# A change to a kernel

A Trainium2 kernel in raw Bass. Each change is traced through the code before it is run; then its result is given, and at the end why.

## The inputs

From the reference program:

~~~python
kernel_name = 'mk_adj_ffn_d1_adj_r2_6334aa'
_drawn_inputs = setup_inputs
def setup_inputs(seed: int=0):
    np.random.seed(seed)
    _w = jnp.asarray
    def _rec_inputs():
        import jax
        import jax.numpy as jnp
        _gk = jax.random.key(seed)
        x = -0.0002422 + 1 * jax.random.normal(jax.random.fold_in(_gk, 1), (32, 256, 512), jnp.float32)
        _w = (1.0 + jnp.arange(256, dtype=jnp.float32)) ** (-0.5)
        _w = _w / _w.mean()
        _pij = jnp.clip(0.03125 * _w[:, None] * _w[None, :], 0.0, 1.0)
        _a = jax.random.uniform(jax.random.fold_in(_gk, 2), (32, 256, 256)) < _pij
        adj = _a.astype(jnp.int32)
        return (x, adj)
    x, adj = _rec_inputs()
    def _L0_gnn_setup():
        import jax, jax.numpy as jnp
        import numpy as np
        IN_DIM = 512
        OUT_DIM = 512
        BATCH = 128
        NUM_OBJS = 100
        key = jax.random.key(seed)
        k1, k2, k3, k4, k5 = jax.random.split(key, 5)
        stdv = 1.0 / np.sqrt(OUT_DIM)
        feature = jax.random.normal(k1, (BATCH, NUM_OBJS, IN_DIM), dtype=jnp.float32)
        graph = jax.random.randint(k2, (BATCH, NUM_OBJS, NUM_OBJS), 0, 2, dtype=jnp.int32)
        weight = jax.random.uniform(k3, (IN_DIM, OUT_DIM), dtype=jnp.float32, minval=-stdv, maxval=stdv)
        wq = jax.random.uniform(k4, (IN_DIM, OUT_DIM), dtype=jnp.float32, minval=-stdv, maxval=stdv)
        wk = jax.random.uniform(k5, (IN_DIM, OUT_DIM), dtype=jnp.float32, minval=-stdv, maxval=stdv)
        return {'feature': feature, 'graph': graph, 'weight': weight, 'wq': wq, 'wk': wk}
    _L0_gnn_all = _L0_gnn_setup()
    _L0_gnn_in = {k: v for k, v in _L0_gnn_all.items() if k in ('weight', 'wq', 'wk')}
    del _L0_gnn_all
    def _L0_ffn_setup():
        import jax, jax.numpy as jnp
        import numpy as np
        CAPACITY_FACTOR = 0.5
        NUM_HEADS = 16
        key = jax.random.key(seed)
        ks = jax.random.split(key, 6)
        B, N, D = (4, 2048, 512)
        s = 1.0 / np.sqrt(D)
        return {'token_inputs': jax.random.normal(ks[0], (B, N, D), jnp.float32), 'Wg': jax.random.normal(ks[1], (D, 1), jnp.float32) * s, 'Wq': jax.random.normal(ks[2], (D, D), jnp.float32) * s, 'Wk': jax.random.normal(ks[3], (D, D), jnp.float32) * s, 'Wv': jax.random.normal(ks[4], (D, D), jnp.float32) * s, 'Wo': jax.random.normal(ks[5], (D, D), jnp.float32) * s}
    _L0_ffn_all = _L0_ffn_setup()
    _L0_ffn_in = {k: v for k, v in _L0_ffn_all.items() if k in ('Wg', 'Wq', 'Wk', 'Wv', 'Wo')}
    del _L0_ffn_all
    return {'x': x, 'adj': adj, 'L0_gnn_weight': _L0_gnn_in['weight'], 'L0_gnn_wq': _L0_gnn_in['wq'], 'L0_gnn_wk': _L0_gnn_in['wk'], 'L0_ffn_Wg': _L0_ffn_in['Wg'], 'L0_ffn_Wq': _L0_ffn_in['Wq'], 'L0_ffn_Wk': _L0_ffn_in['Wk'], 'L0_ffn_Wv': _L0_ffn_in['Wv'], 'L0_ffn_Wo': _L0_ffn_in['Wo']}
def setup_inputs(seed=0):
    import zlib
    import numpy as np
    out = dict(_drawn_inputs(seed))
    spreads = {}
    factors = {}
    for name, (base, spread) in spreads.items():
        noise = np.random.default_rng([zlib.crc32(name.encode()), seed]).standard_normal(out[name].shape)
        drawn = base * np.exp(spread * noise) if base else spread * noise
        out[name] = jnp.asarray(drawn.astype(out[name].dtype))
    for name, factor in factors.items():
        out[name] = (out[name] * factor).astype(out[name].dtype)
    return out
~~~

## The kernel

This version passes the check below. Parts that the changes do not touch are left out, as marked.

~~~python
import math
from contextlib import ExitStack
import concourse.bass as bass
from concourse import mybir
def gnn_then_routed_attention(nc, x, adj_t, gnn_w, gnn_wq_t, gnn_wk_t, gate_w, wq, wk, wv, wo, out):
    fp32, fp16, i32 = mybir.dt.float32, mybir.dt.float16, mybir.dt.int32
    ALU, ACT, AX = mybir.AluOpType, mybir.ActivationFunctionType, mybir.AxisListType
    BATCHES, TOKENS, DIM = x.shape
    P = 128
    TC = TOKENS // P
    KC = DIM // P
    PICKED = TOKENS // 2
    HEADS = 16
    DH = DIM // HEADS
    GROUPS = P // DH
    EPS = 1e-5
    TINY = 2.0 ** -126
    FOLD = 2.0 ** -15
    assert PICKED == P and TC == 2 and KC == 4 and GROUPS == KC
    ctx = ExitStack()
    with ctx:
        def sb(name, shape, dt=fp32):
            return ctx.enter_context(nc.sbuf_tensor(name, shape, dt))
        def sem(name):
            return ctx.enter_context(nc.semaphore(name))
        def pair(name, shape):
            return [sb(f"{name}_hi", shape, fp16), sb(f"{name}_lo", shape, fp16)]
        NW = 7
        W_SLOTS = 5
        w_raw = sb("w_raw", [P, W_SLOTS, KC * DIM])
        w_split = [pair(f"w{i}", [P, KC, DIM]) for i in range(NW)]
        gnn_qk = pair("gnn_qk", [P, KC, DIM])
        w_max = sb("w_max", [P, NW])
        w_top = sb("w_top", [3, 4])
        w_diag = sb("w_diag", [3, 4, 3])
        w_bound = sb("w_bound", [P, NW])
        w_pow = sb("w_pow", [P, NW])
        w_rec = sb("w_rec", [P, NW])
        w_scale = sb("w_scale", [P, NW])
        unscale = sb("unscale", [P, 8])
        unscale_alpha = unscale[:, 1:2]
# ... lines 42 to 95 left out
        banks = [ctx.enter_context(nc.psum_tensor(f"bank{i}", [P, DIM], fp32)) for i in range(8)]
        S, B = banks[:4], banks[4:]
# ... lines 98 to 122 left out
        w_rec_ready = sem("w_rec_ready")
        w_scale_ready = sem("w_scale_ready")
        w_hi_ready = sem("w_hi_ready")
        w_lo_ready = sem("w_lo_ready")
        w1_hi_ready = sem("w1_hi_ready")
        w_scaled_ready = sem("w_scaled_ready")
        w_low_by_pool = sem("w_low_by_pool")
        qk_psum = sem("qk_psum")
        qk_hi_ready = sem("qk_hi_ready")
# ... lines 132 to 204 left out
        gate_row_loaded = sem("gate_row_loaded")
        w_loaded = [sem(f"w{i}_loaded") for i in range(NW)]
        x_loaded = [sem(f"x_loaded{i}") for i in range(2)]
        adj_loaded = [sem(f"adj_loaded{i}") for i in range(2)]
        out_stored = [sem(f"out_stored{i}") for i in range(2)]
        WGROUPS = [(0, 2), (2, 3), (3, 6), (6, NW)]
# ... lines 211 to 213 left out
        def periods(engine, period):
            period(0, 0, 0, gnn=True, attn=False, tail=False, nxt=True)
            period(1, 0, 1, gnn=True, attn=True, tail=False, nxt=True)
            with engine.Fori(1, BATCHES // 2 - 1) as half:
                period(half * 2, half, 0, gnn=True, attn=True, tail=True, nxt=True)
                period(half * 2 + 1, half, 1, gnn=True, attn=True, tail=True, nxt=True)
            end = BATCHES // 2
            period(BATCHES - 2, end - 1, 0, gnn=True, attn=True, tail=True, nxt=True)
            period(BATCHES - 1, end - 1, 1, gnn=True, attn=True, tail=True, nxt=False)
            period(BATCHES, end, 0, gnn=False, attn=True, tail=True, nxt=False)
            period(BATCHES + 1, end, 1, gnn=False, attn=False, tail=True, nxt=False)
        def first(t):
            return isinstance(t, int) and t == 0
        def second(t):
            return isinstance(t, int) and t == 1
        def slot(half, par, back):
            return (par - back) % 2, half + (par - back) // 2
        block = ctx.enter_context(nc.Block())
        @block.sync
        def _(sp):
            def load_x(b, buf):
                sp.dma_start(x_in[buf][:, :, :], x_view[b]).then_inc(x_loaded[buf], 16)
            def load_adj(b, buf):
                sp.dma_start(adj_in[buf][:, :, :], adj_view[b]).then_inc(adj_loaded[buf], 16)
            def load_w(i, w):
                sp.dma_start(w_raw[:, i % W_SLOTS, :].rearrange("p (k n) -> p k n", k=KC),
                             w.rearrange("(k p) n -> p k n", p=P)).then_inc(w_loaded[i], 16)
            load_w(0, gnn_wq_t)
            load_w(1, gnn_wk_t)
            load_x(0, 0)
            load_adj(0, 0)
            load_w(2, gnn_w)
            load_x(1, 1)
            load_adj(1, 1)
            sp.dma_start(gate_row[:, :], gate_w.partition_broadcast(P)).then_inc(gate_row_loaded, 16)
            for i, w in ((3, wq), (4, wk), (5, wv), (6, wo)):
                if i >= W_SLOTS:
                    sp.wait_ge(w_lo_ready, i - W_SLOTS + 1)
                load_w(i, w)
            def period(t, half, par, gnn, attn, tail, nxt):
                if nxt and attn:
                    sp.wait_ge(x_mid_ready, (t - 1) * TC + TC)
                    load_x(t + 1, slot(half, par, -1)[0])
                if tail:
                    sp.wait_ge(out_ready, (t - 2) * TC + TC)
                    buf = slot(half, par, 2)[0]
                    sp.dma_start(out_view[t - 2], x_mid[buf][:, :, :]).then_inc(out_stored[buf], 16)
                if gnn and not (isinstance(t, int) and t + 2 >= BATCHES):
                    sp.wait_ge(al_masked_ready, t + 1)
                    load_adj(t + 2, slot(half, par, -2)[0])
            periods(sp, period)
            for buf in range(2):
                sp.wait_ge(out_stored[buf], 16 * (BATCHES // 2))
        @block.gpsimd
        def _(pool):
            pool.memset(half_neg[:, :], -0.5).then_inc(consts_zeroed, 1)
            pool.memset(eps[:, :], EPS).then_inc(consts_zeroed, 1)
            pool.memset(ident[:, :], 0.0).then_inc(consts_zeroed, 1)
            pool.memset(ident16[:, :], 0.0).then_inc(consts_zeroed, 1)
            pool.memset(tie[:, :, :], 0.0).then_inc(consts_zeroed, 1)
            pool.memset(v[1][:, :, :], 0.0).then_inc(consts_zeroed, 1)
            pool.memset(v[0][:, :, :], 1.0).then_inc(consts_zeroed, 1)
            pool.wait_ge(consts_zeroed, 7)
            for m in (ident, ident16):
                pool.affine_select(out=m[:, :], in_=m[:, :], compare_op=ALU.not_equal, fill=1.0, base=0,
                                   pattern=[[-1, P]], channel_multiplier=1).then_inc(consts_ready, 1)
            pool.memset(ones[:, :], 1.0).then_inc(consts_ready, 1)
            pool.iota(rank_row[:, :], pattern=[[1, P]], base=0, channel_multiplier=0,
                      allow_small_or_imprecise_dtypes=True).then_inc(consts_ready, 1)
            pool.affine_select(out=tie[:, :, :], in_=tie[:, :, :], compare_op=ALU.is_ge, fill=-TINY, base=0,
                               pattern=[[-P, TC], [1, TOKENS]], channel_multiplier=-1)\
                .then_inc(consts_ready, 1)
            def inverse_std(n, b, moments_ready, var_ready, rstd_ready):
                pool.wait_ge(moments_ready, b * TC + TC)
                pool.tensor_tensor(var_eps[n][:, :], moments[n][:, :, 1], eps[:, :], ALU.add)\
                    .then_inc(var_ready, 1)
                pool.wait_ge(var_ready, b + 1)
                pool.tensor_tensor(rstd[n][:, :], var_eps[n][:, :], half_neg[:, :], ALU.pow)\
                    .then_inc(rstd_ready, 1)
            def weight_low(i):
                pool.wait_ge(w_hi_ready, i + 1)
                pool.tensor_tensor(w_split[i][1][:, :, :].rearrange("p k n -> p (k n)"), w_raw[:, i % W_SLOTS, :],
                                   w_split[i][0][:, :, :].rearrange("p k n -> p (k n)"), ALU.subtract)\
                    .then_inc(w_low_by_pool, 1)
            inverse_std(0, 0, moments1_ready, var1_ready, rstd1_ready)
            weight_low(2)
            def period(t, half, par, gnn, attn, tail, nxt):
                if attn:
                    inverse_std(1, t - 1, moments2_ready, var2_ready, rstd2_ready)
                    for c in range(TC):
                        pool.wait_ge(xn2_hi_ready, (t - 1) * TC + c + 1)
                        pool.tensor_tensor(xn2_s[1][:, c, :], xn2[:, c, :], xn2_s[0][:, c, :], ALU.subtract)\
                            .then_inc(xn2_lo_ready, 1)
                if second(t):
                    weight_low(4)
                if nxt:
                    inverse_std(0, t + 1, moments1_ready, var1_ready, rstd1_ready)
                if second(t):
                    weight_low(5)
                    weight_low(6)
            periods(pool, period)
        @block.scalar
        def _(act):
            def high(dst, src, psum_sem, count, done, scale=1.0):
                act.wait_ge(psum_sem, count)
                act.activation(dst, src, ACT.Copy, scale=scale).then_inc(done, 1)
            def weight_high(i, k0, k1):
                act.activation(w_split[i][0][:, k0:k1, :].rearrange("p k n -> p (k n)"),
                               w_raw[:, i % W_SLOTS, k0 * DIM:k1 * DIM],
                               ACT.Copy, scale=w_scale[:, i:i + 1]).then_inc(w_hi_ready, 1)
            def scale_weight(i, g):
                act.wait_ge(w_scale_ready, g + 1)
                act.activation(w_raw[:, i % W_SLOTS, :], w_raw[:, i % W_SLOTS, :], ACT.Copy,
                               scale=w_scale[:, i:i + 1]).then_inc(w_scaled_ready, 1)
            def scaled_weight_high(i):
                act.wait_ge(w_scaled_ready, max(1, i - 2))
                act.activation(w_split[i][0][:, :, :].rearrange("p k n -> p (k n)"), w_raw[:, i % W_SLOTS, :],
                               ACT.Copy).then_inc(w_hi_ready, 1)
            def gnn_qk_high(k):
                high(gnn_qk[0][:, k, :], S[k][:, :], qk_psum, k + 1, qk_hi_ready, scale=FOLD)
            act.wait_ge(w_scale_ready, 1)
            weight_high(0, 0, KC // 2)
            weight_high(0, KC // 2, KC)
            gnn_qk_high(0)
            for i in range(2):
                high(xn_t[0][0][:, 2 * i:2 * i + 2, :].rearrange("p k n -> p (k n)"), ps_xt[i][:, :],
                     xt_psum, i + 1, xt_hi_ready)
            for k in range(1, KC):
                gnn_qk_high(k)
            scale_weight(2, 1)
            scaled_weight_high(2)
            def period(t, half, par, gnn, attn, tail, nxt):
                g, a, f = t, t - 1, t - 2
                if tail:
                    high(o_t[0][:, :, :].rearrange("p k n -> p (k n)"), ps_ot[:, :], ot_psum, f + 1, ot_hi_ready)
                def xqk_high(i):
                    high(xqk_t[0][:, 2 * i:2 * i + 2, :].rearrange("p k n -> p (k n)"), ps_xqk[i][:, :],
                         xqk_psum, g * 2 + i + 1, xqk_hi_ready)
                if gnn:
                    xqk_high(0)
                if second(t):
                    scale_weight(4, 2)
                    xqk_high(1)
                if attn:
                    for c in range(TC):
                        act.wait_ge(xn2_ready, a * TC + c + 1)
                        act.activation(xn2_s[0][:, c, :], xn2[:, c, :], ACT.Copy).then_inc(xn2_hi_ready, 1)
                    act.wait_ge(z_ready, a * TC + TC)
                    act.activation(z_exp[:, :], z[:, :], ACT.Exp, scale=-1.0).then_inc(z_exp_ready, 1)
                if second(t):
                    scaled_weight_high(4)
                if tail:
                    high(proj[0][:, :], ps_proj[:, :], proj_psum, f + 1, proj_hi_ready, scale=FOLD)
                if gnn and not second(t):
                    xqk_high(1)
                if attn:
                    if tail:
                        act.wait_ge(out_psum, f * TC + TC)
                    high(pick_t[:, :], ps_pick_t, pick_psum, a + 1, pick_t_ready)
                    high(sel_t[0][:, :, :].rearrange("p k n -> p (k n)"), ps_sel[0][:, :],
                         sel_psum, a * 2 + 1, sel_hi_ready)
                if second(t):
                    scale_weight(5, 2)
                    scaled_weight_high(5)
                if attn:
                    high(q_t[0][:, :, :].rearrange("p k n -> p (k n)"), ps_q[:, :], q_psum, a + 1, q_hi_ready)
                    high(k_t[0][:, :, :].rearrange("p k n -> p (k n)"), ps_k[:, :], k_psum, a + 1, k_hi_ready)
                if nxt:
                    for i in range(2):
                        high(xn_t[1 - par][0][:, 2 * i:2 * i + 2, :].rearrange("p k n -> p (k n)"), ps_xt[i][:, :],
                             xt_psum, (g + 1) * 2 + i + 1, xt_hi_ready)
                if gnn:
                    act.wait_ge(al_bias_ready, g + 1)
                    for c in range(TC):
                        act.activation(al_exp[:, c, :], al_relu[:, c, :], ACT.Exp, bias=al_bias[:, c:c + 1],
                                       scale=unscale_alpha, accum_out=al_sum[:, c:c + 1]).then_inc(al_exp_ready, 1)
                def exponentials(i):
                    act.wait_ge(s_bias_ready, a * GROUPS + i + 1)
                    for j in range(KC):
                        h = 4 * i + j
                        last = act.activation(e[:, i, j, :], ps_scores[i][:, j * P:j * P + P], ACT.Exp,
                                              bias=s_bias[:, h:h + 1], scale=unscale_scores)
                    last.then_inc(e_ready, 1)
                def y_high(c):
                    high(y[0][:, c, :], ps_y[c][:, :], y_psum, g * TC + c + 1, y_hi_ready)
                if attn:
                    exponentials(0)
                    exponentials(1)
                    high(v[0][:, :, 0:DH], ps_v[:, :].rearrange("p (h d) -> p h d", d=DH),
                         v_psum, a + 1, v_hi_ready)
                    exponentials(2)
                if gnn:
                    y_high(0)
                if second(t):
                    scale_weight(6, 3)
                    scaled_weight_high(6)
                if attn:
                    exponentials(3)
                if gnn:
                    y_high(1)
                if first(t):
                    act.wait_ge(w_scale_ready, 3)
                    weight_high(3, 0, KC)
                if attn:
                    for i in range(GROUPS):
                        high(e_t[0][:, i, :, :].rearrange("p k n -> p (k n)"), ps_et[i][:, :],
                             et_psum, a * GROUPS + i + 1, et_hi_ready)
            periods(act, period)
        @block.vector
        def _(dve):
            def low(dst, src, hi, hi_sem, count, done, scale=None):
                dve.wait_ge(hi_sem, count)
                if scale is None:
                    ins = dve.tensor_tensor(dst, src, hi, ALU.subtract)
                else:
                    ins = dve.scalar_tensor_tensor(out=dst, in0=src, scalar=scale, in1=hi,
                                                   op0=ALU.mult, op1=ALU.subtract)
                ins.then_inc(done, 1)
            def weight_maximum(i):
                dve.wait_ge(w_loaded[i], 16)
                dve.tensor_reduce(w_max[:, i:i + 1], w_raw[:, i % W_SLOTS, :], AX.X, ALU.max,
                                  apply_absolute_value=True).then_inc(w_max_ready, 1)
            def weight_tops(g):
                lo, up = WGROUPS[g]
                n = up - lo
                dve.wait_ge(w_top_psum, g + 1)
                dve.tensor_reduce(w_top[0:n, g:g + 1], ps_bound[g][0:n, 0:P], AX.X, ALU.max)\
                    .then_inc(w_top_ready, 1)
                dve.wait_ge(w_top_ready, g + 1)
                dve.tensor_scalar(w_diag[0:n, g, 0:n], ident[0:n, 0:n], w_top[0:n, g:g + 1], None, ALU.mult)\
                    .then_inc(w_diag_ready, 1)
            def weight_scales(g):
                lo, up = WGROUPS[g]
                n = up - lo
                dve.wait_ge(w_bound_psum, g + 1)
                dve.tensor_scalar(w_bound[:, lo:up], ps_bound[g][:, P:P + n], 1e-30, None, ALU.max)\
                    .then_inc(w_bound_ready, 1)
                dve.wait_ge(w_bound_ready, g + 1)
                dve.tensor_scalar(w_pow[:, lo:up].bitcast(i32), w_bound[:, lo:up].bitcast(i32), 0x7F800000, None,
                                  ALU.bitwise_and).then_inc(w_pow_ready, 1)
                dve.wait_ge(w_pow_ready, g + 1)
                dve.reciprocal(w_rec[:, lo:up], w_pow[:, lo:up]).then_inc(w_rec_ready, 1)
                dve.wait_ge(w_rec_ready, g + 1)
                dve.tensor_scalar(w_scale[:, lo:up], w_rec[:, lo:up], 32.0, None, ALU.mult)\
                    .then_inc(w_scale_ready, 1)
            def weight_low(i, hi_sem, count, k0=0, k1=KC):
                low(w_split[i][1][:, k0:k1, :].rearrange("p k n -> p (k n)"),
                    w_raw[:, i % W_SLOTS, k0 * DIM:k1 * DIM],
                    w_split[i][0][:, k0:k1, :].rearrange("p k n -> p (k n)"), hi_sem, count, w_lo_ready,
                    scale=w_scale[:, i:i + 1])
            def gnn_qk_low(k):
                low(gnn_qk[1][:, k, :], S[k][:, :], gnn_qk[0][:, k, :], qk_hi_ready, k + 1, qk_lo_ready, scale=FOLD)
            def statistics_of(n, c, src, stats_ready):
                dve.bn_stats(stats[n][:, c, :], src[:, c, :]).then_inc(stats_ready, 1)
            def moments_of(n, moments_ready):
                dve.drain()
                for c in range(TC):
                    dve.bn_aggr(moments[n][:, c, :], stats[n][:, c, :]).then_inc(moments_ready, 1)
            def normalise(n, dst, src, b, rstd_ready, done):
                dve.wait_ge(rstd_ready, b + 1)
                for c in range(TC):
                    dve.tensor_scalar(dst[:, c, :], src[:, c, :], moments[n][:, c, 0:1], rstd[n][:, c:c + 1],
                                      ALU.subtract, ALU.mult).then_inc(done, 1)
            def xt_low(b, buf):
                for i in range(2):
                    low(xn_t[buf][1][:, 2 * i:2 * i + 2, :].rearrange("p k n -> p (k n)"), ps_xt[i][:, :],
                        xn_t[buf][0][:, 2 * i:2 * i + 2, :].rearrange("p k n -> p (k n)"),
                        xt_hi_ready, b * 2 + i + 1, xt_lo_ready)
            dve.wait_ge(consts_ready, 5)
            weight_maximum(0)
            weight_maximum(1)
            weight_tops(0)
            weight_scales(0)
            dve.wait_ge(w_scale_ready, 1)
            for k in range(0, KC, 2):
                dve.tensor_scalar(w_split[1][0][:, k:k + 2, :].rearrange("p k n -> p (k n)"),
                                  w_raw[:, 1, k * DIM:(k + 2) * DIM],
                                  w_scale[:, 1:2], None, ALU.mult).then_inc(w1_hi_ready, 1)
            dve.scalar_tensor_tensor(out=unscale[:, 1:2], in0=w_pow[:, 0:1], scalar=1.0 / (1024.0 * FOLD),
                                     in1=w_pow[:, 1:2], op0=ALU.mult, op1=ALU.mult).then_inc(unscale_ready, 1)
# ... lines 494 to 496 left out
            moments_of(0, moments1_ready)
            weight_low(0, w_hi_ready, 2)
            weight_low(1, w1_hi_ready, 2)
            normalise(0, xn, x_in[0], 0, rstd1_ready, xn_ready)
            weight_maximum(2)
# ... lines 502 to 505 left out
            for k in range(1, KC):
                gnn_qk_low(k)
            dve.wait_ge(w_scale_ready, 2)
            dve.tensor_scalar(unscale[:, 2:3], w_pow[:, 2:3], 1.0 / 32.0, None, ALU.mult).then_inc(unscale_ready, 1)
            weight_maximum(3)
            def period(t, half, par, gnn, attn, tail, nxt):
# ... lines 512 to 536 left out
                if attn:
# ... lines 538 to 540 left out
                    moments_of(1, moments2_ready)
                if second(t):
                    weight_low(3, w_hi_ready, 4, 0, KC // 2)
                if tail:
                    low(o_t[1][:, :, :].rearrange("p k n -> p (k n)"), ps_ot[:, :],
# ... lines 546 to 553 left out
                def xqk_low(i):
                    low(xqk_t[1][:, 2 * i:2 * i + 2, :].rearrange("p k n -> p (k n)"), ps_xqk[i][:, :],
                        xqk_t[0][:, 2 * i:2 * i + 2, :].rearrange("p k n -> p (k n)"),
                        xqk_hi_ready, g * 2 + i + 1, xqk_lo_ready)
                if gnn:
                    xqk_low(0)
                if second(t):
                    xqk_low(1)
                if attn:
# ... lines 563 to 571 left out
                if tail:
                    low(proj[1][:, :], ps_proj[:, :], proj[0][:, :], proj_hi_ready, f + 1, proj_lo_ready, scale=FOLD)
                if gnn and not second(t):
                    xqk_low(1)
                if attn:
                    dve.wait_ge(z_exp_ready, a + 1)
                    dve.tensor_scalar(z_den[:, :], z_exp[:, :], 1.0, None, ALU.add).then_inc(z_den_ready, 1)
                    if second(t):
                        weight_low(3, w_hi_ready, 4, KC // 2, KC)
                    dve.wait_ge(sel_psum, a * 2 + 2)
                    dve.tensor_copy(sel_t[1][:, :, :].rearrange("p k n -> p (k n)"), ps_sel[1][:, :])\
                        .then_inc(sel_lo_ready, 1)
                    dve.wait_ge(z_den_ready, a + 1)
                    dve.reciprocal(gate[:, :], z_den[:, :]).then_inc(gate_ready, 1)
                def output_gate():
                    dve.wait_ge(gate_ready, a + 1)
                    dve.tensor_scalar(gate_out[buf_a][:, :], gate[:, :], unscale_out, None, ALU.mult)\
                        .then_inc(gate_out_ready, 1)
                if attn and not second(t):
                    output_gate()
                if tail:
                    for c in range(TC):
                        dve.wait_ge(out_psum, f * TC + c + 1)
                        dve.scalar_tensor_tensor(out=x_mid[buf_f][:, c, :], in0=ps_out[c][:, :],
                                                 scalar=gate_out[buf_f][:, c:c + 1], in1=x_mid[buf_f][:, c, :],
                                                 op0=ALU.mult, op1=ALU.add).then_inc(out_ready, 1)
                if nxt:
                    buf_n, half_n = slot(half, par, -1)
                    dve.wait_ge(x_loaded[buf_n], half_n * 16 + 16)
                    for c in range(TC):
                        statistics_of(0, c, x_in[buf_n], stats1_ready)
                    moments_of(0, moments1_ready)
                    normalise(0, xn, x_in[buf_n], g + 1, rstd1_ready, xn_ready)
                if first(t):
                    xt_low(g + 1, 1 - par)
                if attn:
                    low(q_t[1][:, :, :].rearrange("p k n -> p (k n)"), ps_q[:, :],
                        q_t[0][:, :, :].rearrange("p k n -> p (k n)"), q_hi_ready, a + 1, q_lo_ready)
                    if second(t):
                        weight_maximum(6)
                    low(k_t[1][:, :, :].rearrange("p k n -> p (k n)"), ps_k[:, :],
                        k_t[0][:, :, :].rearrange("p k n -> p (k n)"), k_hi_ready, a + 1, k_lo_ready)
                if gnn:
                    dve.wait_ge(alpha_psum, g + 1)
                    dve.wait_ge(adj_loaded[buf_g], half * 16 + 16)
                    dve.scalar_tensor_tensor(out=al_masked[:, :, :].rearrange("p c n -> p (c n)"),
                                             in0=adj_in[buf_g][:, :, :].rearrange("p c n -> p (c n)"), scalar=0.0,
                                             in1=ps_alpha[:, :], op0=ALU.not_equal, op1=ALU.mult)\
                        .then_inc(al_masked_ready, 1)
                    dve.wait_ge(al_masked_ready, g + 1)
                    for c in range(TC):
                        dve.tensor_scalar(al_relu[:, c, :], al_masked[:, c, :], 0.0, None, ALU.max, ALU.max,
                                          accum_out=al_max[:, c:c + 1]).then_inc(al_relu_ready, 1)
                    dve.wait_ge(al_relu_ready, g * TC + TC)
                    dve.tensor_scalar(al_bias[:, :], al_max[:, :], unscale_alpha, -1.0, ALU.mult, ALU.mult)\
                        .then_inc(al_bias_ready, 1)
                if second(t):
                    weight_tops(3)
                if nxt and not first(t):
                    xt_low(g + 1, 1 - par)
                if second(t):
                    weight_scales(3)
                    dve.scalar_tensor_tensor(out=unscale[:, 6:7], in0=w_pow[:, 5:6], scalar=1.0 / (1024.0 * FOLD),
                                             in1=w_pow[:, 6:7], op0=ALU.mult, op1=ALU.mult).then_inc(unscale_ready, 1)
                    dve.wait_ge(unscale_ready, 4)
                    output_gate()
                if first(t):
                    weight_maximum(4)
                if attn:
                    dve.wait_ge(scores_psum, a + 1)
                    for i in range(GROUPS):
                        dve.tensor_reduce(s_max[:, 4 * i:4 * i + 4],
                                          ps_scores[i][:, :].rearrange("p (j n) -> p j n", n=P), AX.X, ALU.max)\
                            .then_inc(s_max_ready, 1)
                        dve.wait_ge(s_max_ready, a * GROUPS + i + 1)
                        dve.tensor_scalar(s_bias[:, 4 * i:4 * i + 4], s_max[:, 4 * i:4 * i + 4], unscale_scores, -1.0,
                                          ALU.mult, ALU.mult).then_inc(s_bias_ready, 1)
                if gnn:
                    dve.wait_ge(al_exp_ready, g * TC + TC)
                    dve.reciprocal(al_rec[:, :], al_sum[:, :]).then_inc(al_rec_ready, 1)
                    dve.wait_ge(al_rec_ready, g + 1)
                    for c in range(TC):
                        dve.tensor_scalar(alpha[0][:, c, :], al_exp[:, c, :], al_rec[:, c:c + 1], None, ALU.mult)\
                            .then_inc(alpha_hi_ready, 1)
                    for c in range(TC):
                        low(alpha[1][:, c, :], al_exp[:, c, :], alpha[0][:, c, :], alpha_hi_ready,
                            g * TC + c + 1, alpha_lo_ready, scale=al_rec[:, c:c + 1])
                if attn:
                    low(v[1][:, :, 0:DH], ps_v[:, :].rearrange("p (h d) -> p h d", d=DH), v[0][:, :, 0:DH],
                        v_hi_ready, a + 1, v_lo_ready)
                if gnn:
                    for c in range(TC):
                        low(y[1][:, c, :], ps_y[c][:, :], y[0][:, c, :], y_hi_ready, g * TC + c + 1, y_lo_ready)
                if first(t):
                    weight_maximum(5)
                    weight_tops(2)
                    weight_scales(2)
                    dve.scalar_tensor_tensor(out=unscale[:, 4:5], in0=w_pow[:, 3:4],
                                             scalar=1.0 / (1024.0 * math.sqrt(DH)), in1=w_pow[:, 4:5],
                                             op0=ALU.mult, op1=ALU.mult).then_inc(unscale_ready, 1)
                if attn:
                    for i in range(GROUPS):
                        low(e_t[1][:, i, :, :].rearrange("p k n -> p (k n)"), ps_et[i][:, :],
                            e_t[0][:, i, :, :].rearrange("p k n -> p (k n)"), et_hi_ready,
                            a * GROUPS + i + 1, et_lo_ready)
            dve.wait_ge(unscale_ready, 2)
            dve.wait_ge(gate_row_loaded, 16)
            periods(dve, period)
        @block.tensor
        def _(pe):
            PASSES = ((0, 0), (0, 1), (1, 0))
            def product(dst, steps, lhs, rhs, passes=range(3)):
                for n in passes:
                    l, r = PASSES[n]
                    for k in range(steps):
                        last = pe.matmul(dst, lhs(l, k), rhs(r, k), start=(n == 0 and k == 0),
                                         stop=(n == 2 and k == steps - 1))
                return last
            def weight_rows(g):
                lo, up = WGROUPS[g]
                pe.transpose(ps_bound[g][0:up - lo, 0:P], w_max[:, lo:up], ident[:, :]).then_inc(w_top_psum, 1)
            def weight_bounds(g):
                lo, up = WGROUPS[g]
                n = up - lo
                pe.wait_ge(w_diag_ready, g + 1)
                pe.matmul(ps_bound[g][:, P:P + n], ones[0:n, :], w_diag[0:n, g, 0:n], start=True, stop=True)\
                    .then_inc(w_bound_psum, 1)
            def transpose_x(b):
                pe.wait_ge(xn_ready, b * TC + TC)
                for i in range(2):
                    for k in (2 * i, 2 * i + 1):
                        for c in range(TC):
                            at = (k % 2) * TOKENS + c * P
                            last = pe.transpose(ps_xt[i][:, at:at + P], xn[:, c, k * P:k * P + P], ident[:, :])
                    last.then_inc(xt_psum, 1)
            pe.wait_ge(consts_ready, 5)
            pe.wait_ge(w_max_ready, 2)
            weight_rows(0)
            weight_bounds(0)
            def gnn_qk_product(k, passes):
                return product(S[k][:, :], KC, lambda p, o: w_split[0][p][:, o, k * P:k * P + P],
                               lambda p, o: w_split[1][p][:, o, :], passes)
            for o in range(KC):
                pe.wait_ge(w_hi_ready, o // 2 + 1)
                pe.wait_ge(w1_hi_ready, o // 2 + 1)
                for k in range(KC):
                    pe.matmul(S[k][:, :], w_split[0][0][:, o, k * P:k * P + P], w_split[1][0][:, o, :],
                              start=(o == 0), stop=False)
            pe.wait_ge(w_lo_ready, 2)
            for k in range(KC):
                gnn_qk_product(k, range(1, 3)).then_inc(qk_psum, 1)
                if k == 0:
                    transpose_x(0)
                    pe.wait_ge(w_max_ready, 3)
                    weight_rows(1)
                if k == 1:
                    weight_bounds(1)
            pe.wait_ge(qk_hi_ready, KC)
            pe.wait_ge(qk_lo_ready, 1)
            def head_scores(tiles, groups):
                for j in tiles:
                    for n, (l, r) in enumerate(PASSES):
                        for i in groups:
                            rows = slice(i * DH, i * DH + DH)
                            last = pe.matmul(ps_scores[i][:, j * P:j * P + P], q_t[l][rows, j, :], k_t[r][rows, j, :],
                                             start=(n == 0), stop=(n == 2))
                return last
            def project(passes):
                return product(ps_proj[:, :], KC, lambda p, k: o_t[p][:, k, :],
                               lambda p, k: w_split[6][p][:, k, :], passes)
            def period(t, half, par, gnn, attn, tail, nxt):
                g, a, f = t, t - 1, t - 2
                x_t = xn_t[par]
                def xqk(j, passes=range(3)):
                    return product(ps_xqk[j // 2][:, (j % 2) * TOKENS:(j % 2 + 1) * TOKENS], KC,
                                   lambda p, k: gnn_qk[p][:, k, j * P:j * P + P], lambda p, k: x_t[p][:, k, :],
                                   passes)
                def scores_t(m):
                    return product(ps_alpha[:, m * TOKENS:(m + 1) * TOKENS], KC,
                                   lambda p, k: x_t[p][:, k, m * P:m * P + P], lambda p, k: xqk_t[p][:, k, :])
# ... lines 752 to 769 left out
                if tail:
                    pe.wait_ge(ot_lo_ready, f + 1)
                    project(range(2))
                if second(t):
                    xqk(3).then_inc(xqk_psum, 1)
                if attn:
# ... lines 776 to 779 left out
                if tail:
                    project((2,)).then_inc(proj_psum, 1)
                if gnn and not second(t):
                    xqk(3).then_inc(xqk_psum, 1)
                if second(t):
                    pe.wait_ge(xqk_lo_ready, g * 2 + 2)
                    scores_t(0)
                def pick_part(p):
                    for k in range(KC):
                        for c in range(TC):
                            last = pe.matmul(ps_sel[p][:, k * P:k * P + P], xn2_s[p][:, c, k * P:k * P + P],
                                             pick[:, c, :], start=(c == 0), stop=(c == TC - 1))
                    last.then_inc(sel_psum, 1)
# ... lines 793 to 806 left out
                if attn:
                    pe.wait_ge(xn2_lo_ready, a * TC + TC)
                    pick_part(1)
                if gnn and not second(t):
                    pe.wait_ge(xqk_lo_ready, g * 2 + 2)
                    scores_t(0)
                if attn:
                    pe.wait_ge(sel_hi_ready, a + 1)
                    pe.wait_ge(sel_lo_ready, a + 1)
                    for w, ps, done in ((3, ps_q, q_psum), (4, ps_k, k_psum)):
                        if second(t) and w == 3:
                            pe.wait_ge(w_lo_ready, 4)
                        if second(t) and w == 4:
                            pe.wait_ge(w_low_by_pool, 2)
                        for j in range(KC):
                            last = product(ps[:, j * P:j * P + P], KC, lambda p, k: w_split[w][p][:, k, j * P:j * P + P],
                                           lambda p, k: sel_t[p][:, k, :])
                        last.then_inc(done, 1)
                if gnn:
                    scores_t(1).then_inc(alpha_psum, 1)
                if nxt:
                    if tail:
                        pe.wait_ge(out_ready, f * TC + TC)
                    transpose_x(g + 1)
                if attn:
                    pe.wait_ge(q_lo_ready, a + 1)
                    pe.wait_ge(k_lo_ready, a + 1)
                    pe.wait_ge(pick_t_ready, a + 1)
                    if second(t):
                        pe.wait_ge(w_max_ready, NW)
                        weight_rows(3)
                    head_scores(range(2), range(GROUPS - 1))
                    if gnn:
                        pe.wait_ge(al_masked_ready, g + 1)
                    head_scores(range(2), (GROUPS - 1,))
                    last = head_scores(range(2, KC), range(GROUPS))
                    last.then_inc(scores_psum, 1)
                    if second(t):
                        weight_bounds(3)
                    if nxt:
                        pe.wait_ge(xt_lo_ready, (g + 1) * 2 + 1)
                    elif tail:
                        pe.wait_ge(out_ready, f * TC + TC)
                    if second(t):
                        pe.wait_ge(w_low_by_pool, 3)
                    product(ps_v[:, :], KC, lambda p, k: sel_t[p][:, k, :], lambda p, k: w_split[5][p][:, k, :])\
                        .then_inc(v_psum, 1)
                if gnn:
                    if second(t):
                        pe.wait_ge(w_bound_ready, 4)
                    if first(t):
                        pe.wait_ge(w_low_by_pool, 1)
                    if nxt:
                        pe.wait_ge(xt_lo_ready, (g + 1) * 2 + 2)
                    for m in range(TC):
                        product(ps_y[m][:, :], KC, lambda p, k: x_t[p][:, k, m * P:m * P + P],
                                lambda p, k: w_split[2][p][:, k, :]).then_inc(y_psum, 1)
                if attn:
                    for i in range(GROUPS):
                        pe.wait_ge(e_ready, a * GROUPS + i + 1)
                        for j in range(KC):
                            last = pe.transpose(ps_et[i][:, j * P:j * P + P], e[:, i, j, :], ident[:, :])
                        last.then_inc(et_psum, 1)
                if gnn:
                    pe.wait_ge(y_lo_ready, g * TC + TC)
                    pe.wait_ge(alpha_lo_ready, g * TC + TC)
                    for c in range(TC):
                        product(ps_msg[c][:, :], TC, lambda p, m: alpha[p][:, m, c * P:c * P + P],
                                lambda p, m: y[p][:, m, :]).then_inc(msg_psum, 1)
                if first(t):
                    pe.wait_ge(w_max_ready, 6)
                    weight_rows(2)
                    weight_bounds(2)
                if attn:
                    pe.wait_ge(et_lo_ready, a * GROUPS + GROUPS)
                    pe.wait_ge(v_lo_ready, a + 1)
                    for i in range(2):
                        for h in range(8 * i, 8 * i + 8):
                            at = (h - 8 * i) * (DH + 1)
                            last = product(ps_o[i][:, at:at + DH + 1], 1,
                                           lambda p, k: e_t[p][:, h % GROUPS, h // GROUPS, :],
                                           lambda p, k: v[p][:, h, :])
                        last.then_inc(o_psum, 1)
                if second(t):
                    pe.wait_ge(w_low_by_pool, 4)
            periods(pe, period)
_NAMES = ["x", "adj_t", "gnn_w", "gnn_wq_t", "gnn_wk_t", "gate_w", "wq", "wk", "wv", "wo"]
def kernel(x, adj, L0_gnn_weight, L0_gnn_wq, L0_gnn_wk, L0_ffn_Wg, L0_ffn_Wq, L0_ffn_Wk, L0_ffn_Wv, L0_ffn_Wo):
    import numpy as _np
    import concourse.bacc as _bacc
    from concourse import mybir as _mybir
    from concourse.bass_utils import run_bass_kernel_spmd as _run
    given = [
        _np.asarray(x), _np.asarray(adj).transpose(0, 2, 1), _np.asarray(L0_gnn_weight),
        _np.asarray(L0_gnn_wq).T, _np.asarray(L0_gnn_wk).T, _np.asarray(L0_ffn_Wg).reshape(-1),
        _np.asarray(L0_ffn_Wq), _np.asarray(L0_ffn_Wk), _np.asarray(L0_ffn_Wv), _np.asarray(L0_ffn_Wo),
    ]
    nc = _bacc.Bacc("TRN2", target_bir_lowering=False, num_devices=1)
    arrays, args = {}, []
    for name, a in zip(_NAMES, given):
        a = _np.ascontiguousarray(a)
        arrays[f"in_{name}"] = a
        args.append(nc.dram_tensor(f"in_{name}", a.shape, _mybir.dt.from_np(a.dtype), kind="ExternalInput").ap())
    args.append(nc.dram_tensor("out_0", given[0].shape, _mybir.dt.float32, kind="ExternalOutput").ap())
    gnn_then_routed_attention(nc, *args)
    result = _run(nc, [arrays], core_ids=[0])
    return result.results[0]["out_0"]
~~~

## The check

Each version is built for the chip and then run in the instruction-level simulator with its race detector on. The run must end, and the outputs must be finite and agree with the reference within bounds. A version can fail by a data race, a semaphore race, a deadlock, NaN or inf, wrong values, a read of memory that it has not written, or a refusal by the build. The simulator fills memory that was never written with NaN and refuses most reads of bytes that still belong to an earlier tile.

## Change 1, to the kernel above

~~~diff
--- before.py
+++ after.py
@@ -310,7 +310,6 @@
                     inverse_std(0, t + 1, moments1_ready, var1_ready, rstd1_ready)
                 if second(t):
                     weight_low(5)
-                    weight_low(6)
             periods(pool, period)
         @block.scalar
         def _(act):
@@ -404,11 +403,11 @@
                     exponentials(2)
                 if gnn:
                     y_high(0)
-                if second(t):
-                    scale_weight(6, 3)
-                    scaled_weight_high(6)
                 if attn:
                     exponentials(3)
+                if second(t):
+                    act.wait_ge(w_scale_ready, 4)
+                    weight_high(6, 0, KC)
                 if gnn:
                     y_high(1)
                 if first(t):
@@ -659,6 +658,8 @@
                 if attn:
                     low(v[1][:, :, 0:DH], ps_v[:, :].rearrange("p (h d) -> p h d", d=DH), v[0][:, :, 0:DH],
                         v_hi_ready, a + 1, v_lo_ready)
+                if second(t):
+                    weight_low(6, w_hi_ready, NW + 1)
                 if gnn:
                     for c in range(TC):
                         low(y[1][:, c, :], ps_y[c][:, :], y[0][:, c, :], y_hi_ready, g * TC + c + 1, y_lo_ready)
@@ -888,7 +889,7 @@
                                            lambda p, k: v[p][:, h, :])
                         last.then_inc(o_psum, 1)
                 if second(t):
-                    pe.wait_ge(w_low_by_pool, 4)
+                    pe.wait_ge(w_lo_ready, 5)
             periods(pe, period)
 _NAMES = ["x", "adj_t", "gnn_w", "gnn_wq_t", "gnn_wk_t", "gate_w", "wq", "wk", "wv", "wo"]
 def kernel(x, adj, L0_gnn_weight, L0_gnn_wq, L0_gnn_wk, L0_ffn_Wg, L0_ffn_Wq, L0_ffn_Wk, L0_ffn_Wv, L0_ffn_Wo):
~~~

### Trace

1. The diff, in order.
 - Pool, period 1: `weight_low(6)` goes. It read `w_raw` slot 6 % 5 = 1 and `w_split[6][0]`, wrote `w_split[6][1]`, and raised `w_low_by_pool`.
 - ACT, period 1: `scale_weight(6, 3)` and `scaled_weight_high(6)` go. After `exponentials(3)` come `act.wait_ge(w_scale_ready, 4)` and `weight_high(6, 0, KC)`, which read `w_raw` slot 1 and `w_scale[:, 6:7]`, write `w_split[6][0]` and raise `w_hi_ready`.
 - DVE, period 1: `weight_low(6, w_hi_ready, NW + 1)` is added between the `v` low and the `y` lows. It writes `w_split[6][1]` and raises `w_lo_ready`.
 - PE, end of period 1: the wait on `w_low_by_pool` for 4 becomes one on `w_lo_ready` for 5.

2. Does anything still need the removed Pool and ACT work? `w_low_by_pool` now rises for weights 2, 4 and 5, reaching 3. The printed PE waits ask for 1 (period 0), 2 and 3 (period 1), and all are reachable; the wait for 4 is gone. `w_scaled_ready` now reaches 3 (weights 2, 4, 5). `scaled_weight_high(5)` asks for max(1, 3) = 3 and weight 4 asks for 2, so both close.

3. Are the values for weight 6 consistent? Slot 1 now stays unscaled. `weight_high` applies `scale=w_scale[:, i:i + 1]`, and the DVE `weight_low` passes `scale=w_scale[:, i:i + 1]` with mult then subtract. High and low therefore both use raw × scale, the same pairing weight 3 uses. The operands are in SBUF with fp16 outputs, which ACT and DVE may write.

4. Is `w_scale_ready` at 4 reachable for the new ACT wait? It rises once per `weight_scales(g)`. Group 0 is in the preamble, group 2 ends period 0, and group 3 is in period 1 before the scores section. Group 1's call is not in the printed lines, but the preamble's `dve.wait_ge(w_scale_ready, 2)` shows it precedes period 0. DVE reaches group 3 before the new `weight_low(6)`, so this wait does not circle back on the new DVE wait.

5. Does the new ACT position circle with DVE? `exponentials(3)` needs `s_bias_ready` at a·4 + 4 with a = 0, so 4, and DVE issues those in the scores section, earlier than the `v` low. `y_high(0)` needs `y_psum` from PE. PE's `ps_y` products come before its wait for `y_lo_ready`, and their waits (`w_bound_ready` 4, `xt_lo_ready`) are served earlier in DVE's stream. ACT therefore can reach `weight_high(6, 0, KC)`.

6. How high does `w_hi_ready` go? Increments, all on ACT:
 - `weight_high(0, 0, KC // 2)` gives 1, and `weight_high(0, KC // 2, KC)` gives 2.
 - `scaled_weight_high(2)` gives 3, in the preamble.
 - `weight_high(3, 0, KC)` gives 4, at the end of period 0.
 - `scaled_weight_high(4)` gives 5, and `scaled_weight_high(5)` gives 6, in period 1.
 - `weight_high(6, 0, KC)` gives 7: one call over the whole range, one `.then_inc(w_hi_ready, 1)`.

 Weight 1's high part is written by DVE and raises `w1_hi_ready`, not this semaphore. The surviving waits agree: Pool's `weight_low(i)` asks for i + 1, that is 3, 5 and 6 for weights 2, 4 and 5, and DVE's weight 3 asks for 4. The removed Pool call asked for 7 on weight 6.

7. What does the new DVE wait ask for? `NW = 7`, so `NW + 1` is 8. Can a later increment supply it? Every remaining increment in ACT's `period` sits under `first(t)` or `second(t)`. Inside `Fori`, t is not an int, and the tail calls pass BATCHES − 2 = 30 and up, so none fires again. The ACT and Pool streams are printed whole. DVE and PE have left-out lines, but no printed line there raises this semaphore. The total stays 7 and `dve.wait_ge(hi_sem, 8)` never passes.

8. Consequence: DVE stops in period 1 before its `y` lows. PE then waits on `y_lo_ready` for 1·2 + 2 = 4, holding only 2 from period 0. ACT and Pool run dry behind them, and SP waits on stores that never come.

9. The remaining place: `w_lo_ready` would be 2 (weights 0, 1), then 3 and 4 (weight 3's halves), then 5 with weight 6. PE's wait for 5 is the right count, but the increment sits behind the stuck instruction. SP's waits for 1 and 2 close in the preamble.

10. Weighing: the scale pairing, engine legality and other counts close. The one fault is the count of 8 against a ceiling of 7, met on every schedule in period 1, before any output is complete. The forecast is a deadlock with DVE waiting on `w_hi_ready`.

Verdict before the run: it deadlocks (chance of passing: 3 in 100).

### Result

The version deadlocked.

~~~text
DeadlockException: Deadlock detected!
simulate(): machine quiescent with 15 timeline(s) still parked — deadlock:
  The program has branches, so an instruction said to be still to come may never run.
  Core 0: DVE is stuck at I-993 (TensorScalarPtr, kernel.py:428): w_hi_ready (Sem111) is 7 and must be >= 8. Everything found on this core that adds to it has run; ACT I-383 
~~~

## Trying a fix

Steps 6 and 7 found this fault. The message's DVE instruction is the new `weight_low(6, w_hi_ready, NW + 1)`: its 8 is `NW + 1`, and its `w_hi_ready` value 7 is the full count. The wait must ask for `NW`; the cut part about ACT adds nothing needed.

~~~diff
--- before.py
+++ after.py
@@ -660,5 +660,5 @@
                         v_hi_ready, a + 1, v_lo_ready)
                 if second(t):
-                    weight_low(6, w_hi_ready, NW + 1)
+                    weight_low(6, w_hi_ready, NW)
                 if gnn:
                     for c in range(TC):
~~~

The seventh increment is that of `weight_high(6, 0, KC)`, so a wait for 7 both passes and covers the whole high part. ACT reaches it after `exponentials(3)`, whose inputs DVE has already supplied. DVE then brings `w_lo_ready` to 5, which PE awaits before `project` in period 2. The residual risk is a hazard in left-out lines that the deadlock hid; it looks small. Chance of passing: 94 in 100.

The patched version passed the check.

The pass confirms that asking for `NW`, 7, closes the wait, and that no second failure was hidden behind it on this check; the patched version was not run on a chip. The patch cures the fault: `weight_low(6, ...)` still waits for its own high part and no order beyond that is added. It gives up no part of the change. The printed lines show no other wait to mend.

## Why change 1 failed

The rule comes from the code and the run: a wait may ask for no more than the increments that can arrive without passing it first and, where nothing else orders the two, no less than the one it needs. Before the change, Pool's `weight_low(i)` computed its count as `i + 1`, which gave weight 6 its own increment. A chip would likely hang too, since the Trainium skill's page on debugging hangs lists an unsatisfiable semaphore wait as a cause (not run).

The trace in hindsight. The forecast was right. Steps 6 and 7 decided it, and both hold.

Step 8 has a false step: "SP waits on stores that never come". SP stops earlier. At t = 2 it needs `out_ready` at (2 - 2)·2 + 2 = 2, which DVE raises in its tail work, after the stuck instruction; at the latest it is held there, before it issues its first store and before any `out_stored` wait.

Step 4 inferred group 1's `weight_scales` from a later wait, because the call itself is left out. Step 7 covered the left-out DVE and PE lines only as unseen; the message settles that doubt, and the pass of the patched version bears out step 9's count of 5 for `w_lo_ready` as reachable.

To carry over. When a change adds a wait on a shared counting semaphore, list every increment that can arrive without passing that wait first and compare the total with the number asked for, checking that an item such as weight 1 does not use a semaphore of its own.
